# A change to a kernel

A Trainium2 kernel in raw Bass. Each change is traced through the code before it is run; then its result is given, and at the end why.

## The inputs

From the reference program:

~~~python
kernel_name = 'mk_seq_preln_d1_jaxref_r8_34a9e8'
~~~

The reference program's inputs, by name, type and shape:

~~~text
L0_attn_x: float32 [4, 1024, 128]
L0_attn_ln1_g: float32 [128]
L0_attn_ln1_b: float32 [128]
L0_attn_ln2_g: float32 [128]
L0_attn_ln2_b: float32 [128]
L0_attn_Wqkv: float32 [128, 384]
L0_attn_Wo: float32 [128, 128]
L0_attn_W1: float32 [128, 512]
L0_attn_b1: float32 [512]
L0_attn_W2: float32 [512, 128]
L0_attn_b2: float32 [128]
L0_ffn_Wq: float32 [128, 128]
L0_ffn_bq: float32 [128]
L0_ffn_Wk: float32 [128, 128]
L0_ffn_bk: float32 [128]
L0_ffn_Wv: float32 [128, 128]
L0_ffn_bv: float32 [128]
L0_ffn_Wo: float32 [128, 128]
L0_ffn_bo: float32 [128]
L0_ffn_Wg: float32 [128, 8]
L0_ffn_bg: float32 [8]
L0_ffn_W1: float32 [8, 128, 512]
L0_ffn_b1: float32 [8, 512]
L0_ffn_W2: float32 [8, 512, 128]
L0_ffn_b2: float32 [8, 128]
L0_ffn_g1: float32 [128]
L0_ffn_be1: float32 [128]
L0_ffn_g2: float32 [128]
L0_ffn_be2: float32 [128]
~~~

## The kernel

This version passes the check below. Parts that the changes do not touch are left out, as marked.

~~~python
from contextlib import ExitStack
import numpy as np
import concourse.bass as bass
from concourse import mybir
F32 = mybir.dt.float32
BF16 = mybir.dt.bfloat16
U32 = mybir.dt.uint32
I32 = mybir.dt.int32
ALU = mybir.AluOpType
ACT = mybir.ActivationFunctionType
AX = mybir.AxisListType
P = 128
B, S, D = 4, 1024, 128
H, DH = 16, 8
E, FF = 8, 512
FC = FF // P
HG = 4
NG = B * H // HG
NQT = S // P
G = 512
GT = G // P
HALVES = S // G
GROUPS = B * HALVES
T = B * S
# ... lines 25 to 27 left out
TOPK = 2
TILES = S // P
BLOCKS = TOPK * TILES + E - 1
SLOTS = BLOCKS * P
ROW = 2 * FF + FC + D
W_BUFS = 4
X_RUN, X_BUFS = 4, 3
Y_RUN, Y_BUFS = 2, 3
# ... lines 36 to 50 left out
QB = 3
# ... lines 52 to 54 left out
EXP_BANKS = 3
# ... lines 56 to 66 left out
    for qh in range(HALVES):
# ... lines 68 to 90 left out
def build(nc, t, out):
    with ExitStack() as ctx:
        def sb(name, shape, dt=F32):
            return ctx.enter_context(nc.sbuf_tensor(name, shape, dt))
        def sem(name):
            return ctx.enter_context(nc.semaphore(name))
        dram = {}
        for n in (1, 2):
            dram[f"qk{n}"] = nc.dram_tensor(f"qk_parts{n}", [len(STORED), 2, NG, 2, DH, 2 * S], BF16, kind="Internal").ap()
# ... lines 100 to 107 stand in the diff
        x_in = t["x"].rearrange("b s d -> (b s) d")
        x_out = out.rearrange("b s d -> (b s) d")
# ... lines 110 to 119 left out
        w_o = {n: sb(f"w_o{n}", [P, P]) for n in (1, 2)}
# ... lines 121 to 125 left out
        cols2 = sb("cols2", [P, 2])
# ... lines 127 to 131 left out
        wg = sb("wg", [P, E])
# ... lines 133 to 151 left out
        rstd = sb("rstd", [P, 2, GT])
# ... lines 153 to 159 stand in the diff
        y_block = rope[1][:, 1, 0:Y_BUFS * Y_RUN * D].rearrange("p (a b d) -> p a b d", a=Y_BUFS, b=Y_RUN)
        xm = sb("xm", [P, GT, D])[:, :, :]
        gate = sb("gate", [P, TILES, E])
        top = sb("top", [P, TILES, 8])
        top_i = sb("top_i", [P, TILES, 8], U32)
        top_f = sb("top_f", [P, TOPK, TILES])
# ... lines 166 to 172 stand in the diff
        blocks_of = sb("blocks_of", [P, 1, E])
# ... lines 174 to 176 left out
        slot_te = sb("slot_te", [P, TILES, E])
# ... lines 178 to 186 stand in the diff
        q_rows = [q_work[:, i, :].rearrange("p (l s) -> p l s", l=2) for i in range(QB)]
        xz = sb("xz", [P, GT, D])[:, :, :]
# ... lines 189 to 214 left out
        banks03 = ctx.enter_context(nc.psum_tensor("banks03", [P, 4, G], F32))
        banks46 = ctx.enter_context(nc.psum_tensor("banks46", [P, EXP_BANKS, G], F32))
        bank = [banks03[:, i, :] for i in range(4)] + [banks46[:, i, :] for i in range(EXP_BANKS)]
# ... lines 218 to 226 left out
        rows_made = sem("rows_made")
        zeroed = sem("zeroed")
        T_BANK, V_BANK, QK_BANK, QK_BANKS, WO_BANK = 3, 2, 4, 3, 7
# ... lines 230 to 333 left out
        class Attention:
# ... lines 335 to 371 left out
            def store_reciprocals(self, sp, b):
                sp.wait_ge(rcp_s["rcp"], B * (self.a - 1) + b + 1)
                sp.dma_start(dram[f"rcp{self.a}"][b, :, :].rearrange("h (c s) -> h c s", s=P), sums_rcp[:, :]).then_inc(rcp_s["out"], 16)
            def reciprocals(self, dve, b):
                done = B * (self.a - 1) + b
                dve.wait_ge(rcp_s["in"], 16 * (done + 1))
                if done:
                    dve.wait_ge(rcp_s["out"], 16 * done)
                dve.reciprocal(sums_rcp[:, :], sums_in[:, :]).then_inc(rcp_s["rcp"], 1)
            def sp_maxima(self, sp, i):
                sp.wait_ge(self.s["max_out"], i + 1)
                for j in range(HG):
# ... lines 384 to 392 stand in the diff
                        self.load(sp, i + QB)
                    if i % HG == 0 and i:
# ... lines 395 to 401 stand in the diff
                        return
                    what, g, c = self.slots[slot - CHUNK_BUFS]
# ... lines 404 to 407 left out
                def chunk(g, c):
                    qt, pair, kh, width, masked = self.chunks[c]
                    q, k, to = q_rows[g % QB], k_rows[g % QB], self.buf_of("chunk", g, c)
# ... lines 411 to 474 left out
                for i in range(-1, NG):
# ... lines 476 to 481 stand in the diff
                            chunk(i + ahead, n)
                        if what == "transposes" and i + ahead < NG:
                            maxima(i + ahead)
            def dve(self, dve):
# ... lines 486 to 514 left out
                for i in range(-1, NG):
                    if i % HG == 1 and i > 1:
                        self.reciprocals(dve, i // HG - 1)
                    for what, ahead, n in self.order:
                        if what == "maxima" and i + ahead < NG:
# ... lines 520 to 526 stand in the diff
                    if g:
# ... lines 528 to 538 left out
                def values(i, v):
# ... lines 540 to 544 left out
                    if i:
                        act.wait_ge(self.out[qh], 16 * i)
                    act.activation(o_sums[:, qh, :], bank[7], ACT.Copy).then_inc(s["sums"], 1)
                for i in range(-1, NG):
# ... lines 549 to 559 stand in the diff
                        pool.wait_ge(s["values"], (g - QB + 1) * self.nv)
                    pool.wait_ge(proj[self.a].s["v_kept"], proj[self.a].base + HALVES * (g // HG + 1))
                    src = v_all[:, bass.ts(g, NQT * HG * DH)].rearrange("p (k j d) -> p k j d", k=NQT, j=HG)
                    pool.tensor_copy(v_ones[g % QB][:, :, :, 0:DH], src).then_inc(s["v_in"], 1)
                def store(i, qh):
                    pool.wait_ge(s["sums"], HALVES * i + qh + 1)
                    d = dram[f"o{self.a}"][i:i + 1, :, qh * G:(qh + 1) * G].rearrange("o p s -> (o p) s")
                    pool.dma_start(d, o_sums[:, qh, :]).then_inc(self.out[qh], 16)
                v_in(0)
# ... lines 569 to 578 stand in the diff
        ln_out = [sem(f"first_ln_out{i}") for i in range(2)]
        mid = {x: sem(f"mid_{x}") for x in ("heads", "product", "xc", "moments_x", "offset_x", "xd",
                                            "T", "yT", "up", "gelu", "down", "with_b2", "xcx", "xf",
                                            "moments_z", "offset_z", "z", "zo", "xm", "x_out", "z_out", "fold", "folded")}
        heads_here = [sem(f"mid_heads_here{i}") for i in range(2)]
        rows_here = [sem(f"mid_rows_here{i}") for i in range(2)]
        FRONT = ("heads", "product", "xc", "moments", "offset", "xd", "T", "x1T", "x1",
                 "logits")
        end = {x: sem(f"end_{x}") for x in FRONT}
        end.update({x: sem(f"end_{x}") for x in ("gate", "gap", "e2", "picked", "ranks", "sort", "slots", "blocks",
                                                 "scattered", "xs_T", "xsT", "up", "gelu", "down", "y",
                                                 "sum", "link", "tail_moments",
                                                 "tail_offset", "normal", "scaled", "out")})
        end_heads = [sem(f"end_heads_here{i}") for i in range(HALVES)]
        end_x = [sem(f"end_x_here{i}") for i in range(HALVES)]
        end_out = [sem(f"end_stored{i}") for i in range(HALVES)]
        w_here = [sem(f"end_w_here{i}") for i in range(W_BUFS)]
        xs_here = [sem(f"end_xs_here{i}") for i in range(X_BUFS)]
        ys_out = [sem(f"end_ys_out{i}") for i in range(Y_BUFS)]
        picked_up = [sem(f"end_picked_up{i}") for i in range(TILES)]
        LOAD_FROM = GROUPS - QB
        def transposes(pe, to, src):
            for g in range(GT):
                last = pe.transpose(to[:, g * P:(g + 1) * P], src[:, g, :], ident[:, :])
            return last
# ... lines 604 to 612 left out
        e_z, e_headsT = (heads_tok[:, :, :], xa), (headsT, hT)
        e_xc = (xz, yT[:, :].rearrange("p (t d) -> p t d", t=GT))
        e_xd = [front[:, i, :].rearrange("p (t d) -> p t d", t=GT) for i in (0, 1)]
# ... lines 616 to 627 stand in the diff
# ... lines 628 to 650 left out
        made = []
# ... lines 652 to 664 left out
        def _(sp):
# ... lines 666 to 675 left out
            for n in range(GROUPS):
# ... lines 677 to 687 left out
                if n == 1:
                    for to, src in masks:
                        sp.dma_start(to, src).then_inc(loaded_masks, 16)
            for to, src in late:
                sp.dma_start(to, src).then_inc(loaded_late, 16)
# ... lines 693 to 699 stand in the diff
                b, half = divmod(n, HALVES)
                sp.wait_ge(attend[1].out[half], 16 * HG * (b + 1))
# ... lines 702 to 704 left out
                src = dram["o1"][b * HG:(b + 1) * HG, :, half * G:(half + 1) * G].rearrange("g (j r) s -> (g j) r s", r=32)
                sp.dma_start(m_heads[n % 2], src[:, 0:DH, :]).then_inc(heads_here[n % 2], 16)
                src = dram["rcp1"][b, :, half * G:(half + 1) * G].rearrange("h (o s) -> h o s", o=1).broadcast_to([H, DH, G])
# ... lines 708 to 729 left out
            for i in range(GROUPS + 3):
# ... lines 731 to 741 left out
                if 0 <= i - 1 < GROUPS:
# ... lines 743 to 752 stand in the diff
                sp.wait_ge(rcp_s["out"], 16 * (B + q + 1))
# ... lines 754 to 759 stand in the diff
                sp.dma_start(e_rcp[k], src).then_inc(end_heads[k], 16)
                sp.dma_start(e_z[k], tokens(z_d, *divmod(n, HALVES))).then_inc(end_heads[k], 16)
# ... lines 762 to 770 left out
            def load_expert(m):
                q, j = divmod(m, BLOCKS)
# ... lines 773 to 779 stand in the diff
                u = X_LOADS * q + i
                count = min(X_RUN, BLOCKS - X_RUN * i)
                sp.wait_ge(end["scattered"], 16 * TOPK * TILES * (q + 1))
# ... lines 783 to 808 stand in the diff
# ... lines 809 to 812 left out
                    if m + W_BUFS - 1 < B * BLOCKS:
                        load_expert(m + W_BUFS - 1)
                    if j % X_RUN == 0 and j // X_RUN + 2 < X_LOADS:
# ... lines 816 to 823 stand in the diff
                        store_out(q - 1, OUT_AT.index(j))
            store_rows(B - 1, Y_STORES - 1)
# ... lines 826 to 832 left out
        def _(pool):
# ... lines 834 to 890 left out
            for i in range(GROUPS + 3):
# ... lines 892 to 900 left out
# ... lines 901 to 907 stand in the diff
                if q:
                    pool.wait_ge(end["xd"], n - 1)
                pool.tensor_tensor(rstd[:, k, :], ve[:, k, :], minus_half[:, :], ALU.pow).then_inc(end["offset"], 1)
                pool.wait_ge(end["offset"], 2 * n + 1)
                pool.tensor_tensor(offset[:, k, :], rstd[:, k, :], minus_mean[:, k, :], ALU.mult).then_inc(end["offset"], 1)
            def shares(q):
                pool.wait_ge(end["gap"], q + 1)
                pool.tensor_tensor(e2[:, :], e_base[:, :], gap[:, :], ALU.pow).then_inc(end["e2"], 1)
            def scatter(q):
# ... lines 917 to 929 stand in the diff
                        pool.wait_ge(ys_out[i], 16 * len(range(i, Y_STORES * (q + 1), Y_BUFS)))
# ... lines 931 to 938 stand in the diff
# ... lines 939 to 942 left out
# ... lines 943 to 963 stand in the diff
        def _(pe):
            ready(pe)
# ... lines 966 to 1007 left out
            for i in range(GROUPS + 3):
# ... lines 1009 to 1023 left out
                if 0 <= i - 2 < GROUPS:
                    if i == 2:
                        pe.wait_ge(mid["folded"], 1)
                    proj[2].products(pe, GROUPS + i - 2)
# ... lines 1028 to 1064 stand in the diff
                    last = pe.matmul(to[:, (i + 1) * E:(TILES + 1) * E], ones_b[:, :],
                                     picked[:, i:i + 1, :].broadcast_to([P, TILES - i, E]), start=False, stop=i == TILES - 1)
                last.then_inc(end["ranks"], 1)
            def turn_rows(m):
                q, j = divmod(m, BLOCKS)
                u = X_LOADS * q + j // X_RUN
                pe.wait_ge(xs_here[u % X_BUFS], 16 * (u // X_BUFS + 1))
                if m >= 2:
                    pe.wait_ge(end["xsT"], m - 1)
                pe.transpose(bank[X_BANK + m % 2][:, 0:P], xs_in[:, u % X_BUFS, j % X_RUN, :], ident[:, :]).then_inc(end["xs_T"], 1)
            def up(m):
                pe.wait_ge(w_here[m % W_BUFS], 16 * (m // W_BUFS + 1))
                pe.wait_ge(end["xsT"], m + 1)
                if m >= 2:
                    pe.wait_ge(end["gelu"], FC * (m - 1))
                for f in range(FC):
                    last = pe.matmul(bank[U_BANK + m % 2][:, f * P:(f + 1) * P], expert[:, m % W_BUFS, f * P:(f + 1) * P],
                                     xsT[:, m % 2, :], start=True, stop=True)
                last.then_inc(end["up"], 1)
            def down(m):
                pe.wait_ge(end["gelu"], FC * (m + 1))
                if m >= 2:
                    pe.wait_ge(end["y"], m - 1)
                for f in range(FC):
# ... lines 1089 to 1114 stand in the diff
            def first_moments(n):
# ... lines 1116 to 1148 left out
                dve.tensor_tensor(headsT[:, :], m_heads[n % 2], m_rcp[n % 2], ALU.mult).then_inc(mid["heads"], 1)
# ... lines 1150 to 1168 left out
                dve.tensor_tensor(flat(m_xc), bank[WO_BANK], flat(m_ln[n % 2]), ALU.add).then_inc(mid["xc"], 1)
# ... lines 1170 to 1205 left out
            def end_scale(q, k):
                n = HALVES * q + k
                dve.wait_ge(end_heads[k], 48 * (q + 1))
                if q:
                    dve.wait_ge(end["product"], n - 1)
                dve.tensor_tensor(e_headsT[k][:, :], e_heads[k], e_rcp[k], ALU.mult).then_inc(end["heads"], 1)
# ... lines 1212 to 1225 left out
            def end_add(q, k):
                n = HALVES * q + k
# ... lines 1228 to 1243 stand in the diff
            def rows_of(i):
                return ln_rows[:, i:i + 1, :].broadcast_to([P, GT, D])
            def end_gate(q, k):
# ... lines 1247 to 1253 stand in the diff
                nonlocal linked
# ... lines 1255 to 1268 stand in the diff
                link(dve.tensor_copy(top_f[:, :, :], top_i[:, :, 0:TOPK].rearrange("p t i -> p i t")))
# ... lines 1270 to 1275 left out
                if q:
                    dve.wait_ge(end["ranks"], q)
# ... lines 1278 to 1286 stand in the diff
            def sort(q):
                dve.wait_ge(end["ranks"], q + 1)
                made = SORT_LINKS * q
                def step(ins):
                    nonlocal made
# ... lines 1292 to 1299 stand in the diff
                step(dve.tensor_tensor(earlier[:, :, :], blocks_of[:, :, :].broadcast_to([P, E, E]), before_e[:, :, :], ALU.mult))
# ... lines 1301 to 1303 left out
                for i in range(TOPK):
# ... lines 1305 to 1321 stand in the diff
                    dve.wait_ge(end["up"], m - 1)
                dve.tensor_copy(xsT[:, m % 2, :], bank[X_BANK + m % 2][:, 0:P]).then_inc(end["xsT"], 1)
# ... lines 1324 to 1331 left out
            def combine(q, tile):
                k, g = divmod(tile, GT)
                dve.wait_ge(picked_up[tile], 32 * (q + 1))
                if q == 0 and tile == 0:
# ... lines 1336 to 1344 stand in the diff
                n = HALVES * q + k
                dve.wait_ge(end["sum"], TILES * q + GT * (k + 1))
                end_moments(n, k, e_sum[k], q, (tail_stats, tail_mv, tail_ve, tail_mean), "tail_")
            def finish(q, k):
# ... lines 1349 to 1351 left out
                if q:
# ... lines 1353 to 1384 stand in the diff
                        if j in MOMENTS_AT:
# ... lines 1386 to 1389 left out
        def _(act):
# ... lines 1391 to 1468 left out
                    apply_z(i - 1)
# ... lines 1470 to 1476 stand in the diff
                if q:
                    act.wait_ge(end["T"], n - 1)
                    act.wait_ge(end["scaled"], n - 1)
                for g in range(GT):
                    last = act.activation(e_xd[k][:, g, :], e_xc[k][:, g, :], ACT.Identity, scale=rstd[:, k, g:g + 1],
                                          bias=offset[:, k, g:g + 1])
                last.then_inc(end["xd"], 1)
            def end_x1T(q, k):
                n = HALVES * q + k
# ... lines 1486 to 1492 stand in the diff
                if m >= 2:
                    act.wait_ge(end["down"], m - 1)
# ... lines 1495 to 1497 left out
            def tail_apply(q, k):
# ... lines 1499 to 1502 left out
                for g in range(GT):
# ... lines 1504 to 1518 stand in the diff
    inv = (np.float32(10000.0) ** (-(np.arange(0, DH, 2, dtype=np.float32) / np.float32(DH)))).astype(np.float32)
# ... lines 1520 to 1540 left out
    heads = np.arange(P)
# ... lines 1542 to 1574 left out
~~~

## The check

Each version is built for the chip and then run in the instruction-level simulator with its race detector on. The run must end, and the outputs must be finite and agree with the reference within bounds. A version can fail by a data race, a semaphore race, a deadlock, NaN or inf, wrong values, a read of memory that it has not written, or a refusal by the build. The simulator fills memory that was never written with NaN and refuses most reads of bytes that still belong to an earlier tile. The race detector takes semaphore waits and drains, with what follows from them, as order. Queue order serves between TensorE's matmuls and transposes, except in the row-tile case below; on another engine it does not order a compute instruction's write after an earlier compute instruction's read, whatever the distance. It also counts as data races, when nothing orders them, two engines on one PSUM bank and 32-partition quadrant, reads included; two matmuls from different row tiles of one tiling mode into one bank and quadrant; and two Pool instructions in which different Q7 cores both read or both write the same 16 partitions, the cores being counted from each operand's start partition. A wait on an engine's compute instruction covers its earlier compute instructions. Most reads of SBUF or PSUM bytes last written under another tensor's name are refused, padding included.

## Change 1, to the kernel above

~~~diff
--- before.py
+++ after.py
@@ -100,8 +100,8 @@
             dram[f"o{n}"] = nc.dram_tensor(f"heads_out{n}", [NG, P, S], F32, kind="Internal").ap()
             dram[f"rcp{n}"] = nc.dram_tensor(f"reciprocals{n}", [B, H, S], F32, kind="Internal").ap()
         expert_d = nc.dram_tensor("expert_rows", [E, P, ROW], F32, kind="Internal").ap()
-        xs_d = [nc.dram_tensor(f"sorted_in{i}", [SLOTS, D], F32, kind="Internal").ap() for i in range(2)]
-        ys_d = [nc.dram_tensor(f"sorted_out{i}", [SLOTS, D], F32, kind="Internal").ap() for i in range(2)]
+        xs_d = [nc.dram_tensor(f"sorted_in{i}", [SLOTS, D], F32, kind="Internal").ap() for i in range(B)]
+        ys_d = [nc.dram_tensor(f"sorted_out{i}", [SLOTS, D], F32, kind="Internal").ap() for i in range(B)]
         x_ln_d = nc.dram_tensor("x_ln_d", [T, D], F32, kind="Internal").ap()
         x_mid_d = nc.dram_tensor("x_mid_d", [T, D], F32, kind="Internal").ap()
         z_d = nc.dram_tensor("z_d", [T, D], F32, kind="Internal").ap()
@@ -153,7 +153,7 @@
         parts = sb("parts", [P, 3, 2, G], BF16)
         v_all = sb("v_all", [P, NG * NQT * HG * DH])
         front = sb("front", [P, 4, G])
-        x1s = sb("x1s", [P, 3, TILES, D])
+        x1s = v_all[:, :].rearrange("p (q t d) -> p q t d", q=B, t=TILES)
         xs_in = parts[:, :, :, :].rearrange("p a b c -> p (a b c)").bitcast(F32).rearrange("p (a b d) -> p a b d", a=X_BUFS, b=X_RUN)
         xsT = sb("xsT", [P, 2, P])
         h_block = rope[1][:, 0, :].rearrange("p (i f s) -> p i f s", i=2, f=FC)
@@ -166,7 +166,7 @@
         gap = sb("gap", [P, TILES])
         e2 = sb("e2", [P, TILES])
         esum = sb("esum", [P, TILES])
-        pw = sb("pw", [P, 3, TOPK, TILES])
+        pw = sb("pw", [P, B, TOPK, TILES])
         chosen = sb("chosen", [P, TOPK, TILES, E])
         picked = sb("picked", [P, TILES + 1, E], BF16)
         compared = sb("compared", [P, E, TILES])
@@ -178,9 +178,9 @@
         slot_pick = sb("slot_pick", [P, TOPK, TILES, E])
         slots_f = sb("slots_f", [P, TOPK, TILES])
         block_f = sb("block_f", [P, BLOCKS])
-        slots = sb("slots", [P, 3, TOPK, TILES], U32)
+        slots = sb("slots", [P, B, TOPK, TILES], U32)
         passed = sb("passed", [P, BLOCKS, E - 1])
-        block_expert = sb("block_expert", [P, 2, BLOCKS], I32)
+        block_expert = sb("block_expert", [P, B, BLOCKS], I32)
         k_work = sb("k_work", [P, QB, 2 * S], BF16)
         k_rows = [k_work[:, i, :].rearrange("p (l s) -> p l s", l=2) for i in range(QB)]
         q_work = sb("q_work", [P, QB, 2 * S], BF16)
@@ -384,9 +384,11 @@
                     pair, par = divmod(j, 2)
                     sp.dma_start(q_rows[i % QB][par * HALF + M0:par * HALF + M1, pair, :],
                                  max_T[MAX_ROWS * j:MAX_ROWS * j + MAX_ROWS, :]).then_inc(self.s["max_in"], 16)
-            def sp(self, sp):
+            def sp(self, sp, before_last=None):
                 self.sp_maxima(sp, 0)
                 for i in range(NG - 1):
+                    if i == NG - 2 and before_last:
+                        before_last()
                     self.sp_maxima(sp, i + 1)
                     if i + QB < NG:
                         sp.wait_ge(self.s["scores"], (i + 1) * self.ne)
@@ -395,7 +397,7 @@
                         self.load_sums(sp, i // HG - 1)
                     if i % HG == 1 and i > 1:
                         self.store_reciprocals(sp, i // HG - 1)
-            def pe(self, pe):
+            def pe(self, pe, between=None):
                 s = self.s
                 def free(slot):
                     if slot < CHUNK_BUFS:
@@ -476,6 +478,8 @@
                     for what, ahead, n in self.order:
                         if what == "unit" and i >= 0:
                             unit(i, n)
+                            if i == NG - 1 and between:
+                                between(n)
                         if what == "values" and i >= 0:
                             values(i, n)
                         if what == "chunk" and i + ahead < NG:
@@ -520,7 +524,7 @@
                             maxima(i + ahead)
                         if what == "chunk" and i + ahead < NG:
                             chunk(i + ahead, n)
-            def act(self, act):
+            def act(self, act, between=None):
                 s = self.s
                 def maxima(g):
                     act.wait_ge(s["max_T"], g + 1)
@@ -549,11 +553,13 @@
                     for what, ahead, n in self.order:
                         if what == "unit" and i >= 0:
                             unit(i, n)
+                            if i == NG - 1 and between:
+                                between(n)
                         if what == "values" and i >= 0:
                             values(i, n)
                         if what == "transposes" and i + ahead < NG:
                             maxima(i + ahead)
-            def pool(self, pool):
+            def pool(self, pool, before_last=None):
                 s = self.s
                 def v_in(g):
                     if g >= QB:
@@ -569,10 +575,13 @@
                 for i in range(NG):
                     if i + 1 < NG:
                         v_in(i + 1)
+                    if i == NG - 1 and before_last:
+                        before_last()
                     for qh in range(HALVES):
                         store(i, qh)
-                for qh in range(HALVES):
-                    pool.wait_ge(self.out[qh], 16 * NG)
+                if self.a == 1:
+                    for qh in range(HALVES):
+                        pool.wait_ge(self.out[qh], 16 * NG)
         attend = {a: Attention(a) for a in (1, 2)}
         first = {x: sem(f"first_{x}") for x in ("moments", "offset", "z", "ln")}
         x_here = [sem(f"first_x_here{i}") for i in range(3)]
@@ -616,12 +625,18 @@
         e_x1T = [front[:, i, :] for i in (2, 3)]
         y_picked = prob_slots[:, 0:4, :].rearrange("p a (b i d) -> p (a b) i d", b=2, i=TOPK)
         e_sum, e_normal, e_xm, e_y = ([tile_of(i + k) for k in range(HALVES)] for i in (4, 6, 8, 10))
-        U_BANK, Y_BANK, X_BANK, F_BANK = 0, 2, 4, 6
+        U_BANK, X_BANK, Y_BANK = 0, 4, 6
+        def front_bank(q, k):
+            return bank[k if q == 0 else 2 + k]
         def flat(tile):
             return tile.rearrange("p t d -> p (t d)")
-        SCALE_AT, PRODUCT_AT, ADD_AT, APPLY_AT, TURN_AT, X1T_AT = (0, 1), (0, 1), (1, 2), (2, 3), (3, 4), (3, 4)
-        X1_AT, LOGITS_AT, GATE_AT, CHOOSE_AT, RANKS_AT, SORT_AT, SHARE_AT = (5, 6), (4, 5), (5, 6), 7, 9, 10, 12
-        COMBINE_AT, MOMENTS_AT, NORMAL_AT, FINISH_AT, OUT_AT = (8, 9, 11, 12, 13, 14, 15, 16), (12, 16), (14, 18), (15, 19), (16, 20)
+        AHEAD = 2
+        FIRST_PRODUCT, FIRST_APPLY, FIRST_TURN = ((1, 2), (5, 7)), ((6, 8), (10, 12)), ((9, 11), (13, 15))
+        FIRST_X1T, FIRST_LOGITS, FIRST_RANKS = ((11, 13), (15, 17)), ((14, 15), (18, 19)), (21, 30)
+        SCALE_AT, PRODUCT_AT, ADD_AT, STATISTICS_AT, APPLY_AT = (2, 3), (3, 4), (4, 6), (5, 7), (7, 9)
+        TURN_AT, X1T_AT, X1_AT, LOGITS_AT, GATE_AT = (8, 10), (9, 11), (9, 11), (10, 12), (11, 13)
+        BEST_AT, PLACES_AT, CHOOSE_AT, RANKS_AT, SORT_AT, SHARE_AT = 14, 15, 16, 17, 19, 21
+        COMBINE_AT, MOMENTS_AT, NORMAL_AT, FINISH_AT, OUT_AT = (7, 8, 10, 11, 12, 13, 14, 15), (12, 16), (14, 18), (15, 19), (16, 20)
         SORT_LINKS = 10
         block = ctx.enter_context(nc.Block())
         early, masks, late = [], [], []
@@ -693,7 +708,7 @@
             for to, src in made:
                 sp.dma_start(to, src).then_inc(rows_made, 16)
             sp.wait_ge(set_up, 1)
-            for i in range(2):
+            for i in range(B):
                 sp.dma_start(xs_d[i].rearrange("(k p) d -> p k d", p=P), zeros[:, :, :].broadcast_to([P, BLOCKS, D])).then_inc(zeroed, 16)
             attend[1].sp(sp)
             def load_heads(n):
@@ -743,10 +758,6 @@
                     store_x(i - 1)
                 if LOAD_FROM <= i - 3 < GROUPS:
                     attend[2].load(sp, i - 3 - LOAD_FROM)
-            attend[2].sp(sp)
-            sp.wait_ge(mid["x_out"], 16 * GROUPS)
-            sp.wait_ge(mid["z_out"], 16 * GROUPS)
-            sp.wait_ge(rows_made, 16 * len(made))
             def load_front(q, k):
                 n = HALVES * q + k
                 sp.wait_ge(attend[2].out[k], 16 * HG * (q + 1))
@@ -754,6 +765,10 @@
                 if q:
                     sp.wait_ge(end["heads"], HALVES * (q - 1) + k + 1)
                     sp.wait_ge(end["xc"], HALVES * (q - 1) + k + 1)
+                else:
+                    sp.wait_ge(mid["heads"], GROUPS)
+                    sp.wait_ge(mid["xc"], GROUPS)
+                    sp.wait_ge(mid["z_out"], 16 * GROUPS)
                 src = dram["o2"][q * HG:(q + 1) * HG, :, k * G:(k + 1) * G].rearrange("g (j r) s -> (g j) r s", r=32)
                 sp.dma_start(e_heads[k], src[:, 0:DH, :]).then_inc(end_heads[k], 16)
                 src = dram["rcp2"][q, :, k * G:(k + 1) * G].rearrange("h (o s) -> h o s", o=1).broadcast_to([H, DH, G])
@@ -773,7 +788,7 @@
                 sp.wait_ge(end["blocks"], q + 1)
                 if m >= W_BUFS:
                     sp.wait_ge(end["y"], m - W_BUFS + 1)
-                which = sp.value_load(block_expert[0:1, q % 2, j:j + 1], min_val=0, max_val=E - 1)
+                which = sp.value_load(block_expert[0:1, q, j:j + 1], min_val=0, max_val=E - 1)
                 sp.dma_start(expert[:, m % W_BUFS, :], expert_d[bass.ds(which, 1), :, :].rearrange("o p r -> (o p) r")
                              ).then_inc(w_here[m % W_BUFS], 16)
             def load_rows(q, i):
@@ -783,26 +798,29 @@
                 if u >= X_BUFS:
                     b, r = divmod(u - X_BUFS, X_LOADS)
                     sp.wait_ge(end["xs_T"], BLOCKS * b + min(X_RUN * (r + 1), BLOCKS))
-                src = xs_d[q % 2][X_RUN * i * P:(X_RUN * i + count) * P, :].rearrange("(k p) d -> p k d", p=P)
+                src = xs_d[q][X_RUN * i * P:(X_RUN * i + count) * P, :].rearrange("(k p) d -> p k d", p=P)
                 sp.dma_start(xs_in[:, u % X_BUFS, 0:count, :], src).then_inc(xs_here[u % X_BUFS], 16)
             def store_rows(q, i):
                 u = Y_STORES * q + i
                 count = min(Y_RUN, BLOCKS - Y_RUN * i)
                 sp.wait_ge(end["y"], BLOCKS * q + Y_RUN * i + count)
-                if q >= 2:
-                    sp.wait_ge(end["sum"], TILES * (q - 1))
-                to = ys_d[q % 2][Y_RUN * i * P:(Y_RUN * i + count) * P, :].rearrange("(k p) d -> p k d", p=P)
+                to = ys_d[q][Y_RUN * i * P:(Y_RUN * i + count) * P, :].rearrange("(k p) d -> p k d", p=P)
                 sp.dma_start(to, y_block[:, u % Y_BUFS, 0:count, :]).then_inc(ys_out[u % Y_BUFS], 16)
+            def load_first_fronts():
+                for k in range(HALVES):
+                    load_front(0, k)
+            attend[2].sp(sp, load_first_fronts)
+            sp.wait_ge(mid["x_out"], 16 * GROUPS)
+            sp.wait_ge(rows_made, 16 * len(made))
+            for k in range(HALVES):
+                load_front(1, k)
+            for m in range(W_BUFS - 1):
+                load_expert(m)
+            for i in range(2):
+                load_rows(0, i)
             attend[2].load_sums(sp, B - 1)
             for k in range(HALVES):
-                load_front(0, k)
-            attend[2].store_reciprocals(sp, B - 1)
-            for k in range(HALVES):
-                load_front(1, k)
-            for i in range(2):
-                load_rows(0, i)
-            for m in range(W_BUFS - 1):
-                load_expert(m)
+                load_front(2, k)
             for q in range(B):
                 for j in range(BLOCKS):
                     m = BLOCKS * q + j
@@ -816,8 +834,10 @@
                         load_rows(q, j // X_RUN + 2)
                     if j in (BLOCKS - 4, BLOCKS - 3) and q + 1 < B:
                         load_rows(q + 1, j - BLOCKS + 4)
-                    if j in (13, 14) and q + 2 < B:
-                        load_front(q + 2, j - 13)
+                    if q == 0 and j == 2:
+                        attend[2].store_reciprocals(sp, B - 1)
+                    if q == 0 and j in (13, 14):
+                        load_front(3, j - 13)
                     if j in (9, 10) and q:
                         load_x(q - 1, j - 9)
                     if j in OUT_AT and q:
@@ -901,7 +921,6 @@
                 if 0 <= i - 1 < GROUPS:
                     root(i - 1, 1, "z", "z")
                     add_be2(i - 1)
-            attend[2].pool(pool)
             def end_root(q, k):
                 n = HALVES * q + k
                 pool.wait_ge(end["moments"], 4 * n + 4)
@@ -917,13 +936,11 @@
                 pool.wait_ge(end["slots"], q + 1)
                 pool.wait_ge(end["x1"], HALVES * (q + 1))
                 if q == 0:
-                    pool.wait_ge(zeroed, 32)
-                if q >= 2:
-                    pool.wait_ge(end["xs_T"], BLOCKS * (q - 1))
+                    pool.wait_ge(zeroed, 16 * B)
                 for tile in range(TILES):
                     for i in range(TOPK):
-                        pool.indirect_dma_start(xs_d[q % 2], bass.IndirectOffsetOnAxis(slots[:, q % 3, i, tile:tile + 1], 0),
-                                                x1s[:, q % 3, tile, :], None).then_inc(end["scattered"], 16)
+                        pool.indirect_dma_start(xs_d[q], bass.IndirectOffsetOnAxis(slots[:, q, i, tile:tile + 1], 0),
+                                                x1s[:, q, tile, :], None).then_inc(end["scattered"], 16)
             def pick_up(q, tile):
                 if tile == 0:
                     for i in range(Y_BUFS):
@@ -931,8 +948,8 @@
                 if q:
                     pool.wait_ge(end["sum"], TILES * (q - 1) + tile + 1)
                 for i in range(TOPK):
-                    pool.indirect_dma_start(y_picked[:, tile, i, :], None, ys_d[q % 2],
-                                            bass.IndirectOffsetOnAxis(slots[:, q % 3, i, tile:tile + 1], 0)
+                    pool.indirect_dma_start(y_picked[:, tile, i, :], None, ys_d[q],
+                                            bass.IndirectOffsetOnAxis(slots[:, q, i, tile:tile + 1], 0)
                                             ).then_inc(picked_up[tile], 16)
             def tail_root(q, k):
                 n = HALVES * q + k
@@ -943,21 +960,30 @@
                 pool.wait_ge(end["tail_offset"], 2 * n + 1)
                 pool.tensor_tensor(tail_offset[:, k, :], tail_rstd[:, k, :], tail_mean[:, k, :],
                                    ALU.mult).then_inc(end["tail_offset"], 1)
-            for q in range(-1, B + 1):
-                if q + 1 < B:
+            def first_fronts():
+                for q in range(AHEAD):
                     for k in range(HALVES):
-                        end_root(q + 1, k)
+                        end_root(q, k)
+                shares(0)
+                scatter(0)
+            attend[2].pool(pool, first_fronts)
+            shares(1)
+            scatter(1)
+            for q in range(B + 1):
+                if q + AHEAD < B:
+                    for k in range(HALVES):
+                        end_root(q + AHEAD, k)
                 if q >= 1:
                     for tile in range(GT):
                         pick_up(q - 1, tile)
-                if q + 1 < B:
-                    shares(q + 1)
+                if q + AHEAD < B:
+                    shares(q + AHEAD)
                 if q >= 1:
                     for tile in range(GT, TILES):
                         pick_up(q - 1, tile)
                     tail_root(q - 1, 0)
-                if q + 1 < B:
-                    scatter(q + 1)
+                if q + AHEAD < B:
+                    scatter(q + AHEAD)
                 if q >= 1:
                     tail_root(q - 1, 1)
         @block.tensor
@@ -1028,37 +1054,35 @@
                     proj[2].values(pe, GROUPS + i - 2)
             pe.wait_ge(proj[2].s["products"], 4 * 2 * GROUPS)
             pe.wait_ge(proj[2].s["v_kept"], 2 * GROUPS)
-            attend[2].pe(pe)
-            pe.wait_ge(attend[2].s["chunk_max"], NG * attend[2].nc)
-            pe.wait_ge(attend[2].s["max_out"], NG)
-            pe.wait_ge(attend[2].s["exps"], NG * attend[2].ne)
-            pe.wait_ge(attend[2].s["sums"], HALVES * NG)
             def end_heads_product(q, k):
                 n = HALVES * q + k
                 pe.wait_ge(end["heads"], n + 1)
-                if q and k == 0:
+                if q == 0 and k == 0:
+                    pe.wait_ge(attend[2].s["chunk_max"], NG * attend[2].nc)
+                    pe.wait_ge(attend[2].s["max_out"], NG)
+                if q >= 2 and k == 0:
                     pe.wait_ge(end["sort"], SORT_LINKS * q)
-                elif q:
+                elif q >= 2:
                     pe.wait_ge(end["gate"], HALVES * q)
                 for g in range(GT):
-                    last = pe.matmul(bank[F_BANK + k][:, g * P:(g + 1) * P], e_headsT[k][:, g * P:(g + 1) * P], w_o[2][:, :],
+                    last = pe.matmul(front_bank(q, k)[:, g * P:(g + 1) * P], e_headsT[k][:, g * P:(g + 1) * P], w_o[2][:, :],
                                      start=True, stop=True)
                 last.then_inc(end["product"], 1)
             def end_turn(q, k):
                 n = HALVES * q + k
                 pe.wait_ge(end["xd"], n + 1)
                 pe.wait_ge(end["xc"], n + 1)
-                transposes(pe, bank[F_BANK + k], e_xd[k]).then_inc(end["T"], 1)
+                transposes(pe, front_bank(q, k), e_xd[k]).then_inc(end["T"], 1)
             def end_logits(q, k):
                 pe.wait_ge(end["x1T"], HALVES * q + k + 1)
                 for g in range(GT):
-                    last = pe.matmul(bank[F_BANK + k][:, g * E:(g + 1) * E], e_x1T[k][:, g * P:(g + 1) * P], wg[:, :],
+                    last = pe.matmul(front_bank(q, k)[:, g * E:(g + 1) * E], e_x1T[k][:, g * P:(g + 1) * P], wg[:, :],
                                      start=True, stop=True)
                 last.then_inc(end["logits"], 1)
             def ranks(q):
                 pe.wait_ge(end["picked"], q + 1)
                 pe.wait_ge(end["gate"], HALVES * (q + 1))
-                to = bank[F_BANK]
+                to = front_bank(q, 0)
                 pe.matmul(to[:, 0:(TILES + 1) * E], before_b[:, :], picked[:, :, :].rearrange("p t e -> p (t e)"),
                           start=True, stop=False)
                 for i in range(TILES):
@@ -1089,26 +1113,39 @@
                     last = pe.matmul(bank[Y_BANK + m % 2][:, 0:P], h_block[:, m % 2, f, :],
                                      expert[:, m % W_BUFS, FF + f * D:FF + (f + 1) * D], start=f == 0, stop=f == FC - 1)
                 last.then_inc(end["down"], 1)
-            for q in range(-1, B):
+            def first_fronts(u):
+                for q in range(AHEAD):
+                    if u in FIRST_PRODUCT[q]:
+                        end_heads_product(q, FIRST_PRODUCT[q].index(u))
+                    if u in FIRST_TURN[q]:
+                        end_turn(q, FIRST_TURN[q].index(u))
+                    if u in FIRST_LOGITS[q]:
+                        end_logits(q, FIRST_LOGITS[q].index(u))
+                    if u == FIRST_RANKS[q]:
+                        ranks(q)
+            attend[2].pe(pe, first_fronts)
+            pe.wait_ge(attend[2].s["exps"], NG * attend[2].ne)
+            pe.wait_ge(attend[2].s["sums"], HALVES * NG)
+            turn_rows(0)
+            pe.wait_ge(end["slots"], 1)
+            pe.wait_ge(end["gate"], HALVES)
+            for q in range(B):
                 for j in range(BLOCKS):
                     m = BLOCKS * q + j
-                    if q >= 0:
-                        if m == 0:
-                            turn_rows(0)
-                        up(m)
-                        if m + 1 < B * BLOCKS:
-                            turn_rows(m + 1)
-                        if m:
-                            down(m - 1)
-                    if q + 1 < B:
+                    up(m)
+                    if m + 1 < B * BLOCKS:
+                        turn_rows(m + 1)
+                    if m:
+                        down(m - 1)
+                    if q + AHEAD < B:
                         if j in PRODUCT_AT:
-                            end_heads_product(q + 1, PRODUCT_AT.index(j))
+                            end_heads_product(q + AHEAD, PRODUCT_AT.index(j))
                         if j in TURN_AT:
-                            end_turn(q + 1, TURN_AT.index(j))
+                            end_turn(q + AHEAD, TURN_AT.index(j))
                         if j in LOGITS_AT:
-                            end_logits(q + 1, LOGITS_AT.index(j))
+                            end_logits(q + AHEAD, LOGITS_AT.index(j))
                         if j == RANKS_AT:
-                            ranks(q + 1)
+                            ranks(q + AHEAD)
             down(B * BLOCKS - 1)
         @block.vector
         def _(dve):
@@ -1228,16 +1265,17 @@
                 dve.wait_ge(end["product"], n + 1)
                 if q:
                     dve.wait_ge(end["xd"], n - 1)
-                dve.tensor_tensor(flat(e_xc[k]), bank[F_BANK + k], flat(e_z[k]), ALU.add).then_inc(end["xc"], 1)
+                dve.tensor_tensor(flat(e_xc[k]), front_bank(q, k), flat(e_z[k]), ALU.add).then_inc(end["xc"], 1)
+            def front_moments(q, k):
+                n = HALVES * q + k
                 dve.wait_ge(end["xc"], n + 1)
                 end_moments(n, k, e_xc[k], q, (stats, mv, ve, minus_mean), "")
             def end_x1(q, k):
                 n = HALVES * q + k
                 dve.wait_ge(end["xd"], n + 1)
-                if q >= 3:
-                    dve.wait_ge(end["sum"], TILES * (q - 2))
-                    dve.wait_ge(end["scattered"], 16 * TOPK * TILES * (q - 2))
-                to = x1s[:, q % 3, k * GT:(k + 1) * GT, :]
+                if n == 0:
+                    dve.wait_ge(attend[2].s["v_in"], NG)
+                to = x1s[:, q, k * GT:(k + 1) * GT, :]
                 dve.tensor_tensor(to, e_xd[k], rows_of(0), ALU.mult).then_inc(end["scaled"], 1)
                 dve.wait_ge(end["scaled"], n + 1)
                 dve.tensor_tensor(to, to, rows_of(1), ALU.add).then_inc(end["x1"], 1)
@@ -1247,7 +1285,7 @@
                 n = HALVES * q + k
                 dve.wait_ge(end["logits"], n + 1)
                 dve.tensor_tensor(gate[:, k * GT:(k + 1) * GT, :],
-                                  bank[F_BANK + k][:, 0:GT * E].rearrange("p (t e) -> p t e", e=E),
+                                  front_bank(q, k)[:, 0:GT * E].rearrange("p (t e) -> p t e", e=E),
                                   bg_rows[:, :, :].broadcast_to([P, GT, E]), ALU.add).then_inc(end["gate"], 1)
             linked = 0
             def link(ins):
@@ -1255,14 +1293,16 @@
                 linked += 1
                 ins.then_inc(end["link"], 1)
                 dve.wait_ge(end["link"], linked)
-            def choose(q):
+            def best(q):
                 dve.wait_ge(end["gate"], HALVES * (q + 1))
                 for tile in range(TILES):
                     last = dve.max(top[:, tile, :], gate[:, tile, :])
                 link(last)
+            def places(q):
                 for tile in range(TILES):
                     last = dve.max_index(top_i[:, tile, :], top[:, tile, :], gate[:, tile, :])
                 link(last)
+            def choose(q):
                 if q:
                     dve.wait_ge(end["e2"], q)
                 dve.tensor_tensor(gap[:, :], top[:, :, 1], top[:, :, 0], ALU.subtract).then_inc(end["gap"], 1)
@@ -1278,9 +1318,7 @@
                 dve.tensor_tensor(picked[:, 0:TILES, :], chosen[:, 0, :, :], chosen[:, 1, :, :], ALU.add).then_inc(end["picked"], 1)
             def share(q):
                 dve.wait_ge(end["e2"], q + 1)
-                if q >= 3:
-                    dve.wait_ge(end["sum"], TILES * (q - 2))
-                w = pw[:, q % 3, :, :]
+                w = pw[:, q, :, :]
                 link(dve.tensor_scalar(esum[:, :], e2[:, :], 1.0, None, ALU.add))
                 link(dve.reciprocal(w[:, 0, :], esum[:, :]))
                 link(dve.tensor_tensor(w[:, 1, :], e2[:, :], w[:, 0, :], ALU.mult))
@@ -1292,8 +1330,8 @@
                     made += 1
                     ins.then_inc(end["sort"], 1)
                     dve.wait_ge(end["sort"], made)
-                within = bank[F_BANK][:, 0:TILES * E].rearrange("p (t e) -> p t e", e=E)
-                total = bank[F_BANK][:, TILES * E:(TILES + 1) * E].rearrange("p (e o) -> p e o", o=1)
+                within = front_bank(q, 0)[:, 0:TILES * E].rearrange("p (t e) -> p t e", e=E)
+                total = front_bank(q, 0)[:, TILES * E:(TILES + 1) * E].rearrange("p (e o) -> p e o", o=1)
                 step(dve.tensor_tensor(compared[:, :, :], total.broadcast_to([P, E, TILES]),
                                        full_blocks[:, :].rearrange("p (o t) -> p o t", o=1).broadcast_to([P, E, TILES]), ALU.is_gt))
                 step(dve.tensor_reduce(blocks_of[:, 0, :], compared[:, :, :], AX.X, ALU.add))
@@ -1305,17 +1343,13 @@
                     last = dve.tensor_tensor(slot_pick[:, i, :, :], chosen[:, i, :, :], slot_te[:, :, :], ALU.mult)
                 step(last)
                 step(dve.tensor_reduce(slots_f[:, :, :], slot_pick[:, :, :, :], AX.X, ALU.add))
-                if q >= 3:
-                    dve.wait_ge(end["sum"], TILES * (q - 2))
-                dve.tensor_copy(slots[:, q % 3, :, :], slots_f[:, :, :]).then_inc(end["slots"], 1)
+                dve.tensor_copy(slots[:, q, :, :], slots_f[:, :, :]).then_inc(end["slots"], 1)
                 step(dve.tensor_tensor(end_of[:, :, :], start_of[:, :, :], blocks_of[:, :, :], ALU.add))
                 ids = block_ids[:, :, :].rearrange("p a e -> p (a e)")[:, 0:BLOCKS].rearrange("p (j o) -> p j o", o=1)
                 step(dve.tensor_tensor(passed[:, :, :], ids.broadcast_to([P, BLOCKS, E - 1]),
                                        end_of[:, :, 0:E - 1].broadcast_to([P, BLOCKS, E - 1]), ALU.is_ge))
                 step(dve.tensor_reduce(block_f[:, :], passed[:, :, :], AX.X, ALU.add))
-                if q >= 2:
-                    dve.wait_ge(end["y"], BLOCKS * (q - 1))
-                dve.tensor_copy(block_expert[:, q % 2, :], block_f[:, :]).then_inc(end["blocks"], 1)
+                dve.tensor_copy(block_expert[:, q, :], block_f[:, :]).then_inc(end["blocks"], 1)
             def keep_rows(m):
                 dve.wait_ge(end["xs_T"], m + 1)
                 if m >= 2:
@@ -1336,9 +1370,9 @@
                     dve.wait_ge(end["link"], linked)
                 if q and g == 0:
                     dve.wait_ge(end["normal"], HALVES * (q - 1) + k + 1)
-                w = pw[:, q % 3, :, :]
+                w = pw[:, q, :, :]
                 link(dve.scalar_tensor_tensor(e_sum[k][:, g, :], y_picked[:, tile, 0, :], w[:, 0, tile:tile + 1],
-                                              x1s[:, q % 3, tile, :], ALU.mult, ALU.add))
+                                              x1s[:, q, tile, :], ALU.mult, ALU.add))
                 dve.scalar_tensor_tensor(e_sum[k][:, g, :], y_picked[:, tile, 1, :], w[:, 1, tile:tile + 1],
                                          e_sum[k][:, g, :], ALU.mult, ALU.add).then_inc(end["sum"], 1)
             def tail_moments(q, k):
@@ -1353,32 +1387,67 @@
                     dve.wait_ge(end_out[k], 16 * q)
                 link(dve.tensor_tensor(e_y[k], e_normal[k], rows_of(2), ALU.mult))
                 dve.tensor_tensor(flat(e_y[k]), flat(e_y[k]), flat(e_xm[k]), ALU.add).then_inc(end["out"], 1)
-            attend[2].reciprocals(dve, B - 1)
-            for q in range(-1, B + 1):
+            for k in range(HALVES):
+                end_scale(0, k)
+            for k in range(HALVES):
+                end_add(0, k)
+                front_moments(0, k)
+            for k in range(HALVES):
+                end_scale(1, k)
+            for k in range(HALVES):
+                end_x1(0, k)
+            for k in range(HALVES):
+                end_add(1, k)
+                front_moments(1, k)
+            for k in range(HALVES):
+                end_gate(0, k)
+            best(0)
+            places(0)
+            choose(0)
+            for k in range(HALVES):
+                end_x1(1, k)
+            sort(0)
+            share(0)
+            for k in range(HALVES):
+                end_gate(1, k)
+            best(1)
+            places(1)
+            choose(1)
+            sort(1)
+            share(1)
+            for q in range(B + 1):
                 for j in range(BLOCKS):
                     m = BLOCKS * q + j
-                    if 0 <= q < B:
+                    if q < B:
                         if m == 0:
                             keep_rows(0)
                         if m + 1 < B * BLOCKS:
                             keep_rows(m + 1)
                     if 0 < m <= B * BLOCKS:
                         keep_y(m - 1)
-                    if q + 1 < B:
+                    if q == 0 and j == 1:
+                        attend[2].reciprocals(dve, B - 1)
+                    if q + AHEAD < B:
                         if j in SCALE_AT:
-                            end_scale(q + 1, SCALE_AT.index(j))
+                            end_scale(q + AHEAD, SCALE_AT.index(j))
                         if j in ADD_AT:
-                            end_add(q + 1, ADD_AT.index(j))
+                            end_add(q + AHEAD, ADD_AT.index(j))
+                        if j in STATISTICS_AT:
+                            front_moments(q + AHEAD, STATISTICS_AT.index(j))
                         if j in X1_AT:
-                            end_x1(q + 1, X1_AT.index(j))
+                            end_x1(q + AHEAD, X1_AT.index(j))
                         if j in GATE_AT:
-                            end_gate(q + 1, GATE_AT.index(j))
+                            end_gate(q + AHEAD, GATE_AT.index(j))
+                        if j == BEST_AT:
+                            best(q + AHEAD)
+                        if j == PLACES_AT:
+                            places(q + AHEAD)
                         if j == CHOOSE_AT:
-                            choose(q + 1)
+                            choose(q + AHEAD)
                         if j == SHARE_AT:
-                            share(q + 1)
+                            share(q + AHEAD)
                         if j == SORT_AT:
-                            sort(q + 1)
+                            sort(q + AHEAD)
                     if q >= 1:
                         if j in COMBINE_AT:
                             combine(q - 1, COMBINE_AT.index(j))
@@ -1470,7 +1539,6 @@
             act.wait_ge(proj[2].s["low"], 2 * GROUPS)
             act.wait_ge(mid["xf"], GROUPS)
             act.wait_ge(mid["x_out"], 16 * GROUPS)
-            attend[2].act(act)
             def end_apply(q, k):
                 n = HALVES * q + k
                 act.wait_ge(end["offset"], 2 * n + 2)
@@ -1486,7 +1554,7 @@
                 act.wait_ge(end["T"], n + 1)
                 if q:
                     act.wait_ge(end["logits"], n - 1)
-                act.activation(e_x1T[k], bank[F_BANK + k], ACT.Identity, scale=cols2[:, 0:1],
+                act.activation(e_x1T[k], front_bank(q, k), ACT.Identity, scale=cols2[:, 0:1],
                                bias=cols2[:, 1:2]).then_inc(end["x1T"], 1)
             def gelu(m):
                 act.wait_ge(end["up"], m + 1)
@@ -1504,15 +1572,22 @@
                     last = act.activation(e_normal[k][:, g, :], e_sum[k][:, g, :], ACT.Identity, scale=tail_rstd[:, k, g:g + 1],
                                           bias=tail_offset[:, k, g:g + 1])
                 last.then_inc(end["normal"], 1)
-            for q in range(-1, B + 1):
+            def first_fronts(u):
+                for q in range(AHEAD):
+                    if u in FIRST_APPLY[q]:
+                        end_apply(q, FIRST_APPLY[q].index(u))
+                    if u in FIRST_X1T[q]:
+                        end_x1T(q, FIRST_X1T[q].index(u))
+            attend[2].act(act, first_fronts)
+            for q in range(B + 1):
                 for j in range(BLOCKS):
-                    if 0 <= q < B:
+                    if q < B:
                         gelu(BLOCKS * q + j)
-                    if q + 1 < B:
+                    if q + AHEAD < B:
                         if j in APPLY_AT:
-                            end_apply(q + 1, APPLY_AT.index(j))
+                            end_apply(q + AHEAD, APPLY_AT.index(j))
                         if j in X1T_AT:
-                            end_x1T(q + 1, X1T_AT.index(j))
+                            end_x1T(q + AHEAD, X1T_AT.index(j))
                     if q >= 1 and j in NORMAL_AT:
                         tail_apply(q - 1, NORMAL_AT.index(j))
 def _rope_tables(half_split):
~~~

### Trace

1. The diff, in order.
 - `xs_d`, `ys_d`: 2 → B=4 DRAM buffers. `x1s`: own tensor → view of `v_all`. `pw`, `slots`, `block_expert`: indexed by q.
 - `Attention.sp/pe/act/pool`: hooks (`before_last`, `between`) in group NG-1=15 or just before it. The final Pool wait on `out` stays for a==1 only.
 - Banks: X 4-5, Y 6-7, U 0-1, `front_bank` 0/1 for q=0, else 2/3. New *_AT tables, `AHEAD = 2`.
 - SP: zeroing of four buffers, `load_front` waits, order of the loads, `store_reciprocals` at j==2.
 - Pool: `first_fronts`, then a loop with `q + AHEAD`.
 - PE: `first_fronts(u)`, main loop from q=0.
 - DVE: `choose` split into `best`/`places`/`choose`, two fronts straight-line, then the loop.
 - ACT: `first_fronts(u)`, loop with `q + AHEAD`.

2. `x1s`. `v_all` holds NG·NQT·HG·DH = 16·8·4·8 = 4096 elements per partition; the view needs B·TILES·D = 4·8·128 = 4096. The tensor name is one. Does a write meet Pool's copy from `v_all`? `end_x1` at n==0 does `dve.wait_ge(attend[2].s["v_in"], NG)`; `v_in(15)` is issued at Pool's i=14, before the hook. All 16 copies are done, and the later fronts follow on DVE. Closed by that wait.

3. Per-batch buffers. `slots`, `pw`, `block_expert`, `xs_d`, `ys_d` now have one entry per q, so each dropped reuse wait (`sum`, `y`, `xs_T`) guarded a reuse that no longer exists. `zeroed` is raised four times by 16; `pool.wait_ge(zeroed, 16 * B)` asks 64. Closed.

4. PSUM. The first product waits `chunk_max` NG·nc and `max_out` NG, which retires the chunk and maxima readers before banks 0-3 are reused. `up(0)` takes bank 0 after `end["slots"]` 1, raised after `sort(0)` has read the bank, and `up(1)` takes bank 1 after `end["gate"]` 2. `turn_rows(0)` on bank 4 and `down` on 6/7 follow the waits on `exps` and `sums`. For q=2, product k=0 waits `sort` 20 and k=1 waits `gate` 4, so the users of 2/3 in front 1 are finished. No conflict found.

5. SP's early loads. The wait on `x_out` now follows `load_front(0, k)`. Could a load overwrite a tile still being stored? The load waits `attend[2].out[k]` 64, which needs ACT's sums of attention 2, and ACT waits `mid["x_out"]` 16·GROUPS before that attention; `z_out` is waited for explicitly. Closed through ACT. The addresses of `e_heads`, `e_rcp` and `expert` are left out, so whether `expert` overlaps attention memory cannot be settled.

6. Interleaving in group 15. ACT's `end_apply(0,0)` at u=6 needs product u=1 and Pool's root. PE's turn at u=9 needs ACT u=6. ACT u=10 needs T≥1 (PE u=9) and the moments of (1,0), for which DVE needs xd 1 and 2 (ACT u=6, 8). PE u=14 needs ACT u=11; PE u=15 needs ACT u=12 and 13; ACT u=15 needs PE u=13 and 14. PE u=21 needs `picked` 1, u=30 `picked` 2. Pool holds group 15's stores until `scatter(0)`; ACT's sums of group 15 need only `out` 16·15, met by group 14. No cycle, provided that the unit list, left out, reaches u=30.

7. Last reciprocals. SP loads sums 3 before its loop; DVE inverts at q=0, j=1; SP stores at j=2; `load_front(3)` waits for it at j=13 and 14. DVE's keep_y(0) at j=1 needs `down(0)` in PE's trip j=1, whose rows and weights are loaded. Closed.

8. Main loop, q=0. DVE at j=2..21 runs front 2: `choose(2)` at j=16, `sort(2)` at 19, `share(2)` at 21. Pool at q=0 runs `end_root(2, k)`, then `shares(2)`, which waits `gap` 3, then `scatter(2)`. At q=0 neither pick-ups nor combines exist, so Pool's wait for j=16 blocks nothing that DVE needs earlier. Closed.

9. Main loop, q=1. Pool's order is `end_root(3, 0)`, `end_root(3, 1)`, `pick_up(0, 0..3)` (GT=4), `shares(3)`, `pick_up(0, 4..7)`, `tail_root(0, 0)`, `scatter(3)`. Does the root hold up the first combine? `end_root(3,1)` needs the moments DVE issues at j=7 by `STATISTICS_AT`, which stands before `combine` in the same trip. Tile 0 at j=7 is reachable, and tiles 1, 2, 3 at j=8, 10, 11 follow.

10. The next Pool item is `shares(3)`: `pool.wait_ge(end["gap"], q + 1)`, thus `gap` ≥ 4. `gap` is raised once per `choose`: choose(0) and choose(1) before the loop, choose(2) at q=0, j=16, choose(3) at q=1, j=16. So `gap` stands at 3 until DVE reaches j=16 of q=1.
 `COMBINE_AT` is (7, 8, 10, 11, 12, 13, 14, 15): DVE calls `combine(0, 4)` at j=12, which does `dve.wait_ge(picked_up[tile], 32 * (q + 1))`, i.e. `picked_up[4]` ≥ 32. The first increments of `picked_up[4]` are the two gathers of `pick_up(0, 4)`, which Pool issues after `shares(3)`.
 Pool waits for DVE's j=16, and DVE at j=12 waits for Pool's next gathers. Can another engine raise either semaphore? `gap` comes from `choose` alone and `picked_up` from `pick_up` alone. Each engine takes its own stream in order, so neither gets past.

11. Check against the old table: `CHOOSE_AT` was 7 and tile 4 was combined at j=12, so `shares` was released five trips before that combine. The new table moves choose to 16, past all the combines, while Pool still has `shares(q + AHEAD)` between the two groups of pick-ups. The guard `q + AHEAD < B` holds at q=1 (3 < 4), so the call is made.

12. Weighing. The cycle of step 10 holds on every schedule and is met in the second batch of the expert loop. An overlap of `expert` with live attention memory would come earlier but rests on left-out lines. The forecast is that the run stops at q=1, with DVE waiting on `picked_up[4]` and Pool on `end["gap"]`, and the others starving behind them.

Verdict before the run: it deadlocks (chance of passing: 3 in 100).

### Result

The version failed with a semaphore race.

~~~text
SemaphoreRace: SP (I-1033) waits for semaphore $213 end_scattered >= 256, which can be met by Pool (I-3198) (incremented it to 16), Pool (I-3201) (incremented it to 32), Pool (I-3204) (incremented it to 48), Pool (I-3207) (incremented it to 64), Pool (I-3210) (incremented it to 80), Pool (I-3213) (incremented it to 96), Pool (I-3216) (incremented it to 112), Pool (I-3219) (incremented it to 128), Pool (I-3222) (incremented it to 144), Pool (I-3225) (incremented it to 160), Pool (I-3228) (incremented it to 176), Pool (I-3231) (incremented it to 192), Pool (I-3234) (incremented it to 208), Pool (I-3237) (incremented it to 224), Pool (I-3240) (incremented it to 240), Pool (I-3243) (incremented it to 256) and also by Pool (I-3234) (incremented it to 208), Pool (I-3237) (incremented it to 224), Pool (I-3240) (incremented it to 240), Pool (I-3243) (incremented it to 256), Pool (I-3254) (increm
~~~

## Trying a fix

SP's `load_rows(0, i)` waits for `end["scattered"]` 16 * 2 * 8 = 256. The listed Pool instructions, I-3198 to I-3243, are the 16 scatters of `scatter(0)`. The message is cut at I-3254, likely in `scatter(1)`. The change issues `scatter(1)` before the expert loop, where neither SP's wait nor batch 0's landings precede it, so its increments can fill the 256 while `scatter(0)` is unfinished. Formerly `sort(1)` followed work on loaded rows. The same slip awaits `scatter(2)`: `sort(2)` at j=19 is unordered against `load_rows(1, 0)` at j=19. A wait for all earlier scatters, inside `scatter`, orders every batch. Step 10's deadlock is separate and also real: `shares(3)` stands before `pick_up(0, 4)`. Pool must finish its pick-ups and `tail_root(q - 1, 0)` before `shares`.

~~~diff
--- before.py
+++ after.py
@@ -938,4 +938,6 @@
                 if q == 0:
                     pool.wait_ge(zeroed, 16 * B)
+                else:
+                    pool.wait_ge(end["scattered"], 16 * TOPK * TILES * q)
                 for tile in range(TILES):
                     for i in range(TOPK):
@@ -977,6 +979,4 @@
                     for tile in range(GT):
                         pick_up(q - 1, tile)
-                if q + AHEAD < B:
-                    shares(q + AHEAD)
                 if q >= 1:
                     for tile in range(GT, TILES):
@@ -984,4 +984,5 @@
                     tail_root(q - 1, 0)
                 if q + AHEAD < B:
+                    shares(q + AHEAD)
                     scatter(q + AHEAD)
                 if q >= 1:
~~~

Each batch's increments now follow those that SP's earlier wait counts. The new wait needs only scatters already issued, so it adds no cycle. At q=1 all gathers and `tail_root(0, 0)` precede `shares(3)`, which j=16 releases; `scatter(3)` is released by `sort(3)` at j=19, before that trip's `finish`, so ACT's j=18 can proceed. The remaining risk is a race or aliasing of memory through left-out lines, which the first message may have hidden. Chance of passing: 66 in 100.

The patched version passed the check.

The pass confirms the two changes together; neither was run alone, the deadlock of step 10 never showed in a run, and the patched version was not run on a chip. The added wait cures the race in every batch. It gives up the overlap of a batch's scatters with the previous batch's: Pool now stands still until those have landed, which two alternating semaphores would avoid. Change 1 otherwise stays whole.

## Why change 1 failed

The deciding rule: where a wait counts DMA increments, an increment that it did not count is safe only if it is ordered after the wait or after the increments that the wait counted. The Trainium skill's DMA page agrees that DMAs in flight on one semaphore can fill each other's count, seen on trn2. A chip could thus load unscattered (zeroed) rows of `xs_d[0]`. Before the change, `keep_rows(0)`, reached through `xs_T` and `xs_here`, put SP's passed wait ahead of `sort(1)`.

The trace in hindsight. No step visited `sp.wait_ge(end["scattered"], 16 * TOPK * TILES * (q + 1))`. Step 3 judged the dropped waits only as buffer reuse, and assumed that giving each batch its own `xs_d` settled everything; the semaphore was still shared. Listing who can increment `end["scattered"]` before the first 256 is observed would have shown it, since DVE's straight-line part runs `sort(1)` ahead of the loop. Step 8 is right that Pool blocks nothing there, but it looked only for blocking: it did not ask whether the increments of `scatter(2)` could fill the 512 for which `load_rows(1, 0)` waits.

Step 12 ranked its find as the first met. The deadlock of steps 10 and 11 follows from the printed order, but lies later, in the second batch, and was not run on its own. Step 11 misread the old table: there `COMBINE_AT` put tile 4 at j=13, six trips after `CHOOSE_AT` 7, which does not change the cycle. The patched version lacks the deadlock: all `pick_up(q - 1, tile)` calls and `tail_root(q - 1, 0)` now precede `shares(q + AHEAD)`.

To carry over. When a change lets a second batch of DMAs be issued before the first batch's completion wait has passed, check whether both count on one semaphore and which wait, now moved, kept them apart; separate buffers do not separate the count.
